# A change to a kernel

A Trainium2 kernel in Tile for eight cores. Each change is traced through the code before it is run; then its result is given, and at the end why.

## The inputs

From the reference program:

~~~python
kernel_name = 'mk_flamingo_gated_d1_seqx_r4_38a899'
~~~

The reference program's inputs, by name, type and shape, before any split over the cores:

~~~text
x: bfloat16 [8, 256, 256]
ctx_512: bfloat16 [8, 256, 128]
g_xattn: bfloat16 [1]
g_ffn: bfloat16 [1]
L0_xattn_Wq: bfloat16 [256, 256]
L0_xattn_bq: bfloat16 [256]
L0_xattn_Wk: bfloat16 [128, 256]
L0_xattn_bk: bfloat16 [256]
L0_xattn_Wv: bfloat16 [128, 256]
L0_xattn_bv: bfloat16 [256]
L0_xattn_Wo: bfloat16 [256, 256]
L0_xattn_bo: bfloat16 [256]
L0_ffn_w1: bfloat16 [8, 256, 704]
L0_ffn_w3: bfloat16 [8, 256, 704]
L0_ffn_w2: bfloat16 [8, 704, 256]
~~~

## The kernel

This version passes the check below.

~~~python
from concourse import bass, mybir
from concourse.libnrt import ArmIdentity, get_dma_mask_from_physical
BF = mybir.dt.bfloat16
F32 = mybir.dt.float32
ALU = mybir.AluOpType
ACT = mybir.ActivationFunctionType
AX = mybir.AxisListType
GROUPS = [list(range(8))]
EIGHT = ("core_a", "core_b", "hbm")
PLACE = {a.logical: a.pa for a in (ArmIdentity(k, n=128) for k in range(128))}
LIMIT = 78.0
EPS_ROOTS = (0.050537109375, 0.00244140625)
def split_mask(mask, n):
    engines = [k for k in range(16) if mask >> k & 1]
    return [sum(1 << k for k in engines[i::n]) for i in range(n)]
def input_shard_spec():
    return {
        "x": (EIGHT, None, None),
        "ctx_512": (EIGHT, None, None),
        "L0_ffn_w1": (EIGHT, None, None),
        "L0_ffn_w3": (EIGHT, None, None),
        "L0_ffn_w2": (EIGHT, None, None),
    }
def kernel(tc, ins, outs):
    nc = tc.nc
    with (
        tc.sbuf_pool(name="const", bufs=1) as cp,
        tc.sbuf_pool(name="work", bufs=2) as wp,
        tc.sbuf_pool(name="pt", bufs=8) as ptp,
        tc.psum_pool(name="ps_s", bufs=2) as pss,
        tc.psum_pool(name="ps_m", bufs=4) as psm,
    ):
        with tc.manual_schedule():
            body(tc, nc, ins, outs[0], cp, wp, ptp, pss, psm)
def body(tc, nc, ins, out, cp, wp, ptp, pss, psm):
    xcr = cp.tile([128, 2, 257], BF, name="xcr")
    rsr = cp.tile([128, 2], F32, name="rsr")
    every = cp.tile([128, 2, 8, 256], BF, name="every")
    safe_all = cp.tile([16, 8, 4], BF, name="safe_all")
    xcr_x = cp.tile([128, 2, 257], BF, name="xcr_x")
    rsr_x = cp.tile([128, 2], F32, name="rsr_x")
    every_x = cp.tile([128, 2, 8, 256], BF, name="every_x")
    brow = cp.tile([128, 2, 16, 32], BF, name="brow")
    nc.vector.memset(brow[:], 0.0)
    ones = cp.tile([128, 256], BF, name="ones")
    nc.vector.memset(ones[:], 1.0)
    zeros = cp.tile([128, 272], BF, name="zeros")
    nc.vector.memset(zeros[:], 0.0)
    wk_pad = cp.tile([128, 16, 32], BF, name="wk_pad")
    nc.vector.memset(wk_pad[:, :, 16:32], 0.0)
    wq_pad = cp.tile([128, 2, 16, 32], BF, name="wq_pad")
    nc.vector.memset(wq_pad[:, :, :, 16:32], 0.0)
    member = cp.tile([128, 4], BF, name="member")
    nc.vector.memset(member[:], 0.0)
    for j in range(4):
        nc.vector.memset(member[32 * j:32 * j + 32, j:j + 1], 1.0)
    bv_row = cp.tile([128, 256], BF, name="bv_row")
    nc.vector.memset(bv_row[:], 0.0)
    wo = cp.tile([128, 3, 256], BF, name="wo")
    nc.vector.memset(wo[:, 2, :], 0.0)
    wo_c = cp.tile([128, 3, 259], BF, name="wo_c")
    nc.vector.memset(wo_c[:, :, 0:2], 0.0)
    wo_sum = cp.tile([128, 3], F32, name="wo_sum")
    wo_mean = cp.tile([128, 3], F32, name="wo_mean")
    xm = cp.tile([128, 2, 259], BF, name="xm")
    for k, root in enumerate(EPS_ROOTS):
        nc.gpsimd.memset(xm[:, :, k:k + 1], root)
    v_aug = cp.tile([128, 2, 16, 17], BF, name="v_aug")
    nc.vector.memset(v_aug[:, :, :, 16:17], 1.0)
    x_sb = cp.tile([128, 2, 256], BF, name="x_sb")
    x_in = ins["x"][0, :, :].rearrange("(p t) d -> t p d", t=2)
    nc.sync.dma_start(out=x_sb[:, 0, :], in_=x_in[0])
    ctx_sb = cp.tile([128, 2, 128], BF, name="ctx_sb")
    nc.scalar.dma_start(out=ctx_sb[:], in_=ins["ctx_512"][0, :, :].rearrange("(p k) c -> p k c", k=2))
    wk_sb = cp.tile([128, 256], BF, name="wk_sb")
    nc.sync.dma_start(out=wk_sb[:], in_=ins["L0_xattn_Wk"][:, :])
    wq_sb = cp.tile([128, 2, 256], BF, name="wq_sb")
    nc.scalar.dma_start(out=wq_sb[:], in_=ins["L0_xattn_Wq"][:, :].rearrange("(k p) c -> p k c", p=128))
    nc.scalar.preload_act_table(ACT.Exp)
    nc.sync.dma_start(out=x_sb[:, 1, :], in_=x_in[1])
    g_sb = cp.tile([128, 2], BF, name="g_sb")
    nc.sync.dma_start(out=g_sb[:, 0:1], in_=ins["g_xattn"][:].unsqueeze(0).partition_broadcast(128))
    nc.sync.dma_start(out=g_sb[:, 1:2], in_=ins["g_ffn"][:].unsqueeze(0).partition_broadcast(128))
    wv_sb = cp.tile([128, 256], BF, name="wv_sb")
    nc.sync.dma_start(out=wv_sb[:], in_=ins["L0_xattn_Wv"][:, :])
    nc.sync.dma_start(out=bv_row[0:1, :], in_=ins["L0_xattn_bv"][:].unsqueeze(0))
    nc.sync.dma_start(out=wo[0:1, 2, :], in_=ins["L0_xattn_bo"][:].unsqueeze(0))
    for k in range(2):
        nc.sync.dma_start(out=wo[:, k, :], in_=ins["L0_xattn_Wo"][k * 128:k * 128 + 128, :])
    w1_sb = cp.tile([128, 2, 768], BF, name="w1_sb")
    w3_sb = cp.tile([128, 2, 768], BF, name="w3_sb")
    w2_sb = cp.tile([128, 6, 256], BF, name="w2_sb")
    nc.sync.dma_start(out=w1_sb[:, :, 0:704], in_=ins["L0_ffn_w1"][0, :, :].rearrange("(k p) f -> p k f", p=128))
    for k in range(2):
        nc.sync.dma_start(out=w3_sb[:, k, 0:704], in_=ins["L0_ffn_w3"][0, k * 128:k * 128 + 128, :])
    nc.sync.dma_start(out=w2_sb[:, 0:5, :], in_=ins["L0_ffn_w2"][0, 0:640, :].rearrange("(k p) f -> p k f", p=128))
    nc.sync.dma_start(out=w2_sb[0:64, 5, :], in_=ins["L0_ffn_w2"][0, 640:704, :])
    mhalf = cp.tile([128, 1], F32, name="mhalf")
    nc.gpsimd.memset(mhalf[:], -0.5)
    for i, b in ((1, "L0_xattn_bk"), (0, "L0_xattn_bq")):
        nc.gpsimd.dma_start(out=brow[0:1, i, :, 0:16], in_=ins[b][:].unsqueeze(0).rearrange("o (h i) -> o h i", i=16))
    ident = cp.tile([128, 128], BF, name="ident")
    nc.gpsimd.affine_select(
        out=ident[:], in_=ones[:, 0:128], compare_op=ALU.is_equal, fill=0.0, base=0,
        pattern=[[-1, 128]], channel_multiplier=1,
    )
    tg = cp.tile([128, 2], F32, name="tg")
    warm = psm.tile([128, 256], F32, name="warm", tag="m")
    def warm_up(n):
        for _ in range(n):
            nc.tensor.matmul(warm[:], lhsT=ones[:, 0:128], rhs=ones[:], start=True, stop=True)
    def turn(src, dst, evac, wide=False):
        n = src.shape[1] // 128
        if wide:
            ps = pss.tile([128, 2048], BF, name="ps_t", tag="s")[:, 0:n * 128].rearrange("p (k c) -> p k c", k=n)
        else:
            ps = psm.tile([128, n, 128], BF, name="ps_t", tag="m")
        for k in range(n):
            nc.tensor.transpose(ps[:, k, :], src[:, k * 128:(k + 1) * 128], ident[:])
        evac(out=dst, in_=ps[:, :, :])
    def power(rs):
        nc.gpsimd.tensor_tensor(out=rs[:], in0=rs[:], in1=mhalf[:], op=ALU.pow)
    def rstd(var, name, eps, engine=nc.gpsimd):
        rs = wp.tile([128, 1], F32, name=name)
        engine.tensor_scalar(out=rs[:], in0=var, scalar1=eps, scalar2=None, op0=ALU.add)
        power(rs)
        return rs
    ctxT = cp.tile([128, 2, 128], BF, name="ctxT")
    kT = cp.tile([128, 4, 256], BF, name="kT")
    km = cp.tile([128, 4], F32, name="km")
    km4 = cp.tile([128, 4, 4], BF, name="km4")
    qTs = [cp.tile([128, 4, 128], BF, name=f"qT{t}") for t in range(2)]
    safes = [cp.tile([128, 1], F32, name=f"safe{g}") for g in range(4)]
    mvs = [cp.tile([128, 2], F32, name=f"mv{t}") for t in range(2)]
    xnTs = [cp.tile([128, 2, 128], BF, name=f"xnT{t}") for t in range(2)]
    wk_l = wk_pad[:].rearrange("p h i -> p (h i)")
    wq_l = wq_pad[:].rearrange("p k h i -> p k (h i)")
    b_l = brow[:].rearrange("p b h i -> p b (h i)")
    V, A = nc.vector.tensor_copy, nc.scalar.copy
    def stats(t):
        st = wp.tile([128, 6], F32, name="st")
        nc.vector.bn_stats(out=st[:], in_=x_sb[:, t, :])
        nc.vector.bn_aggr(out=mvs[t][:], in_=st[:])
    def normed(t, rs, engine=nc.vector):
        xn = wp.tile([128, 256], BF, name="xn")
        engine.tensor_scalar(out=xn[:], in0=x_sb[:, t, :], scalar1=mvs[t][:, 0:1], scalar2=rs[:], op0=ALU.subtract, op1=ALU.mult)
        return xn
    def bias(ps, b, c, n):
        nc.tensor.matmul(ps, lhsT=b_l[:, b, c * 128:(c + 1) * 128], rhs=ones[:, 0:n], start=True, stop=False)
    def idle(ps, n):
        for _ in range(n):
            nc.tensor.matmul(ps, lhsT=zeros[:, 0:128], rhs=ones[:, 0:ps.shape[1]], start=False, stop=False)
    def key(ps, c):
        nc.tensor.matmul(ps, lhsT=wk_l[:, c * 128:(c + 1) * 128], rhs=ctxT[:], start=False, stop=True)
    def query(ps, t, c):
        for k in range(2):
            nc.tensor.matmul(ps, lhsT=wq_l[:, k, c * 128:(c + 1) * 128], rhs=xnTs[t][:, k, :], start=False, stop=(k == 1))
    def bound_keys(c, n, src):
        nc.vector.tensor_reduce(out=km[:, c:c + n], in_=src, axis=AX.X, op=ALU.max, apply_absolute_value=True)
        nc.gpsimd.tensor_tensor(
            out=km4[:, c:c + n, :], in0=km[:, c:c + n].unsqueeze(2).to_broadcast([128, n, 4]),
            in1=member[:].unsqueeze(1).to_broadcast([128, n, 4]), op=ALU.mult,
        )
    def largest(qm, src):
        nc.vector.tensor_reduce(out=qm, in_=src, axis=AX.X, op=ALU.max, apply_absolute_value=True)
    def bound(c2, qm, b_ps):
        for cc in range(2):
            nc.tensor.matmul(
                b_ps[:, 4 * cc:4 * cc + 4], lhsT=qm[:, cc:cc + 1].to_broadcast([128, 128]), rhs=km4[:, 2 * c2 + cc, :],
                start=True, stop=True,
            )
    def judge(g, b_ps, limit):
        ok = wp.tile([128, 8], F32, name="ok")
        nc.vector.tensor_scalar(
            out=ok[:], in0=b_ps, scalar1=limit, scalar2=None, op0=ALU.is_le, op1=ALU.min, accum_out=safes[g][:],
        )
    def rest(ps, n):
        for _ in range(n):
            nc.tensor.matmul(ps, lhsT=zeros[:, 0:128], rhs=zeros[:, 0:ps.free_size()], start=True, stop=True)
    def queries(t, c2):
        ps = psm.tile([128, 264], F32, name="q_ps", tag="m")
        for cc in range(2):
            q = ps[:, cc * 128:cc * 128 + 128]
            bias(q, 0, c2 * 2 + cc, 128)
            query(q, t, c2 * 2 + cc)
        return ps
    def largest_queries(ps):
        qm = wp.tile([128, 2], BF, name="qm")
        largest(qm[:], ps[:, 0:256].rearrange("p (c q) -> p c q", c=2))
        return qm
    def judge_queries(t, c2, ps):
        judge(2 * t + c2, ps[:, 256:264], 4.0 * LIMIT)
    def keep_queries(t, c2, ps, scale=1.0, engine=nc.vector):
        engine.tensor_scalar(
            out=qTs[t][:, c2 * 2:c2 * 2 + 2, :], in0=ps[:, 0:256].rearrange("p (c q) -> p c q", c=2),
            scalar1=scale, scalar2=0.25, op0=ALU.mult, op1=ALU.mult,
        )
    def value_tile():
        return psm.tile([128, 2, 256], F32, name="ps_v", tag="m")
    def values(ps, k):
        nc.tensor.matmul(ps[:, k, :], lhsT=ctxT[:, k, :], rhs=wv_sb[:], start=True, stop=False)
        nc.tensor.matmul(ps[:, k, :], lhsT=ones[:, 0:128], rhs=bv_row[:], start=False, stop=True)
    def keep_values(ps, k):
        nc.vector.tensor_copy(out=v_aug[:, k, :, 0:16], in_=ps[:, k, :].rearrange("p (h i) -> p h i", i=16))
    pts = {}
    o_pss = {}
    ycs = {}
    oTs = {}
    rls = {}
    def scores_in(n, shift=None, between=None):
        t, c2, jp = n // 4, n // 2 % 2, n % 2
        s_ps = pss.tile([128, 2, 2, 2, 128], F32, name="s_ps", tag="s")
        if shift is not None:
            for jj in range(2):
                j = jp * 2 + jj
                for cc in range(2):
                    nc.tensor.matmul(
                        s_ps[:, jj, cc, :, :], lhsT=minus[32 * j:32 * j + 16, :],
                        rhs=shift[32 * j:32 * j + 16, c2 * 2 + cc, :].unsqueeze(1).to_broadcast([16, 2, 128]),
                        start=(cc == 0), stop=False,
                    )
        for cc in range(2):
            if between is not None and cc == 1:
                between()
            for kc in range(2):
                for jj in range(2):
                    j, c = jp * 2 + jj, c2 * 2 + cc
                    nc.tensor.matmul(
                        s_ps[:, jj, cc, kc, :],
                        lhsT=kT[32 * j:32 * j + 16, c, kc * 128:(kc + 1) * 128],
                        rhs=qTs[t][32 * j:32 * j + 16, c, :],
                        start=(shift is None), stop=(shift is None or (cc == 1 and kc == 1)),
                    )
        return s_ps
    def scores_out(n, s_ps, shift=None):
        t, c2 = n // 4, n // 2 % 2
        pt = ptp.tile([128, 2, 2, 2, 128], BF, name="pt")
        if n < 4 and shift is None:
            nc.scalar.activation(out=pt[:], in_=s_ps[:], func=ACT.Exp, scale=safes[n // 2][:])
        else:
            nc.scalar.activation(out=pt[:], in_=s_ps[:], func=ACT.Exp)
        pts[n] = pt
    def scores(n, shift=None):
        scores_out(n, scores_in(n, shift), shift)
    def open_sum(t, c2):
        o_pss[t, c2] = psm.tile([128, 8, 17], F32, name="o_ps", tag="m")[:, :, :]
    def start_sum(t, c2, extra=0):
        if (t, c2) not in o_pss:
            open_sum(t, c2)
        for k in range(1 + extra):
            nc.tensor.matmul(o_pss[t, c2], lhsT=zeros[:, 0:128], rhs=zeros[:, 0:136], start=(k == 0), stop=False)
    def weighted(n, extra=0):
        t, c2, jp = n // 4, n // 2 % 2, n % 2
        o_ps = o_pss[t, c2]
        for _ in range(extra):
            nc.tensor.matmul(o_ps, lhsT=zeros[:, 0:128], rhs=zeros[:, 0:136], start=False, stop=False)
        for jj in range(2):
            for cc in range(2):
                h = cc * 4 + jp * 2 + jj
                for kc in range(2):
                    nc.tensor.matmul(
                        o_ps[:, h, :], lhsT=pts[n][:, jj, cc, kc, :], rhs=v_aug[:, kc, c2 * 8 + h, :],
                        start=False, stop=(jp == 1 and jj == 1 and cc == 1 and kc == 1),
                    )
    ons = {}
    def reciprocals(t, c2):
        if c2 == 0:
            oTs[t] = wp.tile([128, 2, 128], BF, name="oT")
            ons[t] = wp.tile([128, 16, 16], BF, name="on")
        rls[t, c2] = wp.tile([128, 8], F32, name="rl")
        nc.vector.reciprocal(out=rls[t, c2][:], in_=o_pss[t, c2][:, :, 16])
    def divide(t, c2):
        nc.vector.tensor_tensor(
            out=ons[t][:, c2 * 8:c2 * 8 + 8, :], in0=o_pss[t, c2][:, :, 0:16],
            in1=rls[t, c2][:].unsqueeze(2).to_broadcast([128, 8, 16]), op=ALU.mult,
        )
    def turn_o(t, c0, n, wide=False):
        turn(ons[t][:].rearrange("p h i -> p (h i)")[:, c0 * 128:(c0 + n) * 128], oTs[t][:, c0:c0 + n, :], V, wide)
    def turn_half(t, c2, back=None):
        if back is None:
            back = pss.tile([128, 2048], BF, name="back_ps", tag="s")[:, 0:128]
        nc.tensor.transpose(back, ons[t][:, c2 * 8:c2 * 8 + 8, :].rearrange("p h i -> p (h i)"), ident[:])
        nc.vector.tensor_copy(out=oTs[t][:, c2, :], in_=back)
    def sum_wo(k, n):
        nc.vector.tensor_reduce(out=wo_sum[:, k:k + n], in_=wo[:, k:k + n, :], axis=AX.X, op=ALU.add)
    def average_wo(k, n, engine):
        engine.tensor_scalar(
            out=wo_mean[:, k:k + n], in0=wo_sum[:, k:k + n], scalar1=1.0 / 256.0, scalar2=None, op0=ALU.mult,
        )
    def centre_wo(k, engine=nc.vector):
        engine.tensor_scalar(
            out=wo_c[:, k, 2:258], in0=wo[:, k, :], scalar1=wo_mean[:, k:k + 1], scalar2=tg[:, 0:1],
            op0=ALU.subtract, op1=ALU.mult,
        )
    def centred_bias(t):
        ycs[t] = psm.tile([128, 259], F32, name="yc_ps", tag="m")
        nc.tensor.matmul(ycs[t][:], lhsT=ident[:], rhs=xm[:, t, :], start=True, stop=False)
        nc.tensor.matmul(ycs[t][:], lhsT=ones[:, 0:128], rhs=wo_c[:, 2, :], start=False, stop=False)
    def centred(t, c2):
        nc.tensor.matmul(ycs[t][:], lhsT=oTs[t][:, c2, :], rhs=wo_c[:, c2, :], start=False, stop=(c2 == 1))
    def send(src, to, sem):
        return cc_.remote_dma_broadcast_einops(to, src, remote_sem=sem, rearrange="R (S i) d -> S (R i) d")
    def send_xc(t, to, sem):
        xc = wp.tile([128, 257], BF, name="xc")
        nc.scalar.copy(out=xc[:], in_=ycs[t][:, 2:259])
        return send(xc[:], to[:, t, :], sem), xc
    def add_mean(xcm):
        x2 = wp.tile([128, 256], BF, name="x2")
        nc.vector.tensor_tensor(out=x2[:], in0=xcm[:, 0:256], in1=xcm[:, 256:257].to_broadcast([128, 256]), op=ALU.add)
        return x2[:]
    def squares(t):
        sq = wp.tile([128, 258], BF, name="sq")
        rs = wp.tile([128, 1], F32, name="rsf")
        nc.scalar.activation(out=sq[:], in_=ycs[t][:, 0:258], func=ACT.Square, scale=1.0 / 16.0, accum_out=rs[:])
        return rs
    def gate(rs):
        scal = wp.tile([128, 1], F32, name="scal")
        nc.vector.tensor_tensor(out=scal[:], in0=rs, in1=tg[:, 1:2], op=ALU.mult)
        return scal
    def ffn_up(ps, w, xT, lo, hi):
        for f in range(lo, hi):
            for k in range(2):
                nc.tensor.matmul(
                    ps(f), lhsT=w[:, k, f * 128:f * 128 + 128], rhs=xT[:, k, :], start=(k == 0), stop=(k == 1),
                )
    def wide_ps():
        p = pss.tile([128, 1024], F32, name="u_ps", tag="s")
        return lambda f, n=1: p[:, f * 128:(f + n) * 128]
    def part_ps(f0, n0):
        p = psm.tile([128, n0 * 128], F32, name="g_ps", tag="m")
        return lambda f, n=1: p[:, (f - f0) * 128:(f - f0 + n) * 128]
    def turn_ps():
        return psm.tile([128, 2, 128], BF, name="turn_ps", tag="m")
    def ffn_norm(xc, rs):
        xs = wp.tile([128, 256], BF, name="xs")
        nc.vector.tensor_scalar(out=xs[:], in0=xc[:, 0:256], scalar1=rs, scalar2=None, op0=ALU.mult)
        return xs
    def ffn_turn(xs, evac, name):
        ps = turn_ps()
        xT = wp.tile([128, 2, 128], BF, name=name)
        for k in range(2):
            nc.tensor.transpose(ps[:, k, :], xs[:, k * 128:k * 128 + 128], ident[:])
        evac(out=xT[:], in_=ps[:])
        return xT
    def ffn_keep(u_sb, u, f, n, evac):
        evac(out=u_sb[:, f:f + n, :].rearrange("p f c -> p (f c)"), in_=u(f, n))
    def ffn_silu(g, f, n=2):
        sg = wp.tile([128, n * 128], BF, name=f"sg{n}", bufs=4 // n + 1)
        nc.scalar.activation(out=sg[:], in_=g(f, n), func=ACT.Silu)
        return sg
    def ffn_act(hT, sg, u, f, n=2):
        nc.vector.tensor_tensor(out=hT[:, f:f + n, :].rearrange("p f c -> p (f c)"), in0=sg[:], in1=u, op=ALU.mult)
    def ffn_down(f_ps, hT, lo, hi):
        for f in range(lo, hi):
            nc.tensor.matmul(f_ps, lhsT=hT[:, f, :], rhs=w2_sb[:, f, :], start=(f == 0), stop=(f == 5))
    def ffn_out(x2, f_ps, scal):
        res = wp.tile([128, 256], BF, name="res")
        nc.vector.scalar_tensor_tensor(out=res[:], in0=f_ps, scalar=scal[:], in1=x2, op0=ALU.mult, op1=ALU.add)
        return res
    out_t = out[:, :, :].rearrange("b (p t) d -> t p b d", t=2)
    def keep_own(t, res, queue):
        queue.dma_start(out=out_t[t][0:16].rearrange("i b d -> b i d"), in_=res[:])
    def send_home(t, res, sems):
        for arm in tc.SwitchCoreId([mybir.EngineType.Pool, mybir.EngineType.SP], n=128):
            me = arm.logical % 8
            first = arm.logical - me
            home = PLACE[first]
            assert all(PLACE[first + r].die_id == home.die_id for r in range(4))
            if me > 0:
                sem = sems[0] if me < 4 else sems[-1]
                cc_.remote_dma_fused([
                    bass.RemoteDMATransfer(
                        dma_engine_mask=mask,
                        srcs=[res[b * 16:(b + 1) * 16, :]],
                        dsts=[bass.Dst(every[me * 16:(me + 1) * 16, t, b, :], rid=arm.pa.rid, pnc=home.pnc, write_sem=sem.sem)],
                    )
                    for b, mask in enumerate(split_mask(get_dma_mask_from_physical(arm.pa.phys, home.phys), 8))
                ])
            else:
                for sem, lo, hi, stores in (
                    (sems[0], 1, 4, ((1, 4),)), (sems[1], 4, 8, ((4, 6), (6, 8))),
                ):
                    cc_.wait_inc(sem, sum(
                        get_dma_mask_from_physical(PLACE[first + r].phys, home.phys).bit_count() for r in range(lo, hi)
                    ), acquire=[every[lo * 16:hi * 16, t, :, :]])
                    for a, b in stores:
                        nc.sync.dma_start(out=out_t[t][a * 16:b * 16], in_=every[a * 16:b * 16, t, :, :])
    warm_up(8)
    stats(0)
    rs0 = rstd(mvs[0][:, 1:2], "rs", 1e-5, nc.vector)
    turn(ctx_sb[:].rearrange("p k c -> p (k c)"), ctxT[:], A)
    nc.vector.tensor_copy(out=wk_pad[:, :, 0:16], in_=wk_sb[:].rearrange("p (h i) -> p h i", i=16))
    k0 = [pss.tile([128, 1024], F32, name="k0_ps", tag="s") for c in range(2)]
    for c in range(2):
        bias(k0[c][:, 0:256], 1, c, 256)
    nc.gpsimd.tensor_copy(out=wq_pad[:, :, :, 0:16], in_=wq_sb[:].rearrange("p k (h i) -> p k h i", i=16))
    for c in range(2):
        key(k0[c][:, 0:256], c)
        nc.scalar.copy(out=kT[:, c, :], in_=k0[c][:, 0:256])
    xn0 = normed(0, rs0)
    stats(1)
    rs1 = rstd(mvs[1][:, 1:2], "rs", 1e-5)
    turn(xn0[:], xnTs[0][:], V)
    q00 = [psm.tile([128, 128], F32, name="q00_ps", tag="m") for c in range(2)]
    twin = psm.tile([128, 264], F32, name="twin_ps", tag="m")
    bias(twin[:, 0:128], 0, 0, 128)
    for c in range(2):
        bias(q00[c][:], 0, c, 128)
    query(twin[:, 0:128], 0, 0)
    bias(twin[:, 128:256], 0, 1, 128)
    query(twin[:, 128:256], 0, 1)
    for c in range(2):
        query(q00[c][:], 0, c)
    bound_keys(0, 2, kT[:, 0:2, :])
    qm00 = largest_queries(twin)
    nc.scalar.activation(out=tg[:], in_=g_sb[:], func=ACT.Tanh)
    for c in range(2):
        nc.scalar.mul(out=qTs[0][:, c, :], in_=q00[c][:], mul=0.25)
    with tc.collective(replica_groups=GROUPS, shared_outs=[xcr[:], rsr[:], every[:], safe_all[:]], sems=9) as cc_:
        k1 = psm.tile([128, 2, 256], F32, name="k1_ps", tag="m")
        for c in range(2):
            bias(k1[:, c, :], 1, c + 2, 256)
            key(k1[:, c, :], c + 2)
        nc.scalar.copy(out=kT[:, 2:4, :], in_=k1[:])
        bound(0, qm00, twin[:, 256:264])
        s0 = scores_in(0)
        xn1 = normed(1, rs1)
        judge(0, twin[:, 256:264], 4.0 * LIMIT)
        scores_out(0, s0)
        turn(xn1[:], xnTs[1][:], V)
        q01 = queries(0, 1)
        scores(1)
        bound_keys(2, 2, kT[:, 2:4, :])
        keep_queries(0, 1, q01)
        qm01 = largest_queries(q01)
        q10 = queries(1, 0)
        qm10 = largest_queries(q10)
        s2 = scores_in(2)
        bound(1, qm01, q01[:, 256:264])
        judge_queries(0, 1, q01)
        scores_out(2, s2)
        v_ps = value_tile()
        values(v_ps, 0)
        bound(0, qm10, q10[:, 256:264])
        judge_queries(1, 0, q10)
        keep_queries(1, 0, q10, safes[2][:])
        values(v_ps, 1)
        for k in range(2):
            keep_values(v_ps, k)
        for t in range(2):
            nc.gpsimd.tensor_scalar(out=xm[:, t, 2:258], in0=x_sb[:, t, :], scalar1=mvs[t][:, 0:1], scalar2=None, op0=ALU.subtract)
            nc.gpsimd.tensor_copy(out=xm[:, t, 258:259], in_=mvs[t][:, 0:1])
        nc.gpsimd.memset(w2_sb[64:128, 5, :], 0.0)
        for w in (w1_sb, w3_sb):
            nc.gpsimd.memset(w[:, :, 704:768], 0.0)
        scores(3)
        open_sum(0, 0)
        q11 = queries(1, 1)
        qm11 = largest_queries(q11)
        sum_wo(0, 2)
        average_wo(0, 2, nc.gpsimd)
        centre_wo(0, nc.gpsimd)
        rest(o_pss[0, 0], 4)
        scores(4)
        start_sum(0, 0, 2)
        weighted(0)
        bound(1, qm11, q11[:, 256:264])
        judge_queries(1, 1, q11)
        keep_queries(1, 1, q11, safes[3][:])
        sum_wo(2, 1)
        scores(5)
        weighted(1)
        start_sum(0, 1)
        weighted(2)
        reciprocals(0, 0)
        average_wo(2, 1, nc.vector)
        divide(0, 0)
        centre_wo(2)
        scores(6)
        weighted(3)
        back = psm.tile([128, 2, 128], BF, name="ps_t", tag="m")
        reciprocals(0, 1)
        divide(0, 1)
        turn_half(0, 0, back[:, 0, :])
        centre_wo(1)
        scores(7)
        nc.gpsimd.tensor_tensor(
            out=wo_c[:, :, 258], in0=wo_mean[:], in1=tg[:, 0:1].to_broadcast([128, 3]), op=ALU.mult,
        )
        safe4 = cp.tile([128, 4], BF, name="safe4")
        for g in range(4):
            nc.gpsimd.tensor_copy(out=safe4[:, g:g + 1], in_=safes[g][:])
        isafe = cc_.remote_dma_broadcast_einops(safe_all[:], safe4[0:16, :], remote_sem=cc_.sems[2], repeat="R p f -> S p R f")
        centred_bias(0)
        turn_half(0, 1, back[:, 1, :])
        centred(0, 0)
        start_sum(1, 0)
        weighted(4)
        start_sum(1, 1)
        centred(0, 1)
        weighted(5)
        reciprocals(1, 0)
        divide(1, 0)
        weighted(6)
        weighted(7)
        ia, xcA = send_xc(0, xcr, cc_.sems[0])
        rsA = squares(0)
        power(rsA)
        ra = send(rsA[:], rsr[:, 0:1], cc_.sems[7])
        reciprocals(1, 1)
        divide(1, 1)
        centred_bias(1)
        idle(ycs[1][:, 0:128], 1)
        turn_half(1, 0)
        nc.scalar.preload_act_table(ACT.Silu)
        turn_half(1, 1)
        cc_.wait_inc(cc_.sems[0], ia, acquire=[xcr[:, 0, :]])
        xTA = ffn_turn(xcr[:, 0, :], V, "xT")
        centred(1, 0)
        centred(1, 1)
        cc_.wait_inc(cc_.sems[7], ra, acquire=[rsr[:, 0:1]])
        xsA = ffn_norm(xcr[:, 0, :], rsr[:, 0:1])
        ja, xcB = send_xc(1, xcr, cc_.sems[1])
        rsB = squares(1)
        power(rsB)
        rb = send(rsB[:], rsr[:, 1:2], cc_.sems[8])
        cc_.wait_inc(cc_.sems[2], isafe, acquire=[safe_all[:]])
        unsafe = cp.tile([1, 1], mybir.dt.int32, name="unsafe")
        least = cp.tile([1, 1], F32, name="least")
        nc.vector.tensor_reduce(out=least[:], in_=safe_all[0:1, :, :].rearrange("p r f -> p (r f)"), axis=AX.X, op=ALU.min)
        nc.vector.tensor_scalar(out=unsafe[:], in0=least[:], scalar1=0.5, scalar2=None, op0=ALU.is_lt)
        uA, uB = wide_ps(), wide_ps()
        ffn_up(uA, w3_sb, xTA, 0, 3)
        xsTA = ffn_turn(xsA[:], V, "xsT")
        ffn_up(uA, w3_sb, xTA, 3, 6)
        gA = {f: part_ps(f, 2) for f in (0, 2, 4)}
        sgA, sgB = {}, {}
        hTA = wp.tile([128, 6, 128], BF, name="hT")
        hTB = wp.tile([128, 6, 128], BF, name="hT")
        for f in (0, 2, 4):
            ffn_up(gA[f], w1_sb, xsTA, f, f + 2)
            sgA[f] = ffn_silu(gA[f], f)
            if f == 0:
                cc_.wait_inc(cc_.sems[1], ja, acquire=[xcr[:, 1, :]])
                xTB = ffn_turn(xcr[:, 1, :], V, "xT")
        cc_.wait_inc(cc_.sems[8], rb, acquire=[rsr[:, 1:2]])
        xsB = ffn_norm(xcr[:, 1, :], rsr[:, 1:2])
        fA = psm.tile([128, 256], F32, name="f_ps", tag="m")[:]
        ffn_up(uB, w3_sb, xTB, 0, 4)
        xsTB = ffn_turn(xsB[:], A, "xsT")
        ffn_up(uB, w3_sb, xTB, 4, 6)
        for f in (0, 2):
            ffn_act(hTA, sgA[f], uA(f, 2), f)
        u_sb = wp.tile([128, 6, 128], BF, name="u_sb")
        for f in (0, 2):
            ffn_keep(u_sb, uB, f, 2, A)
        ffn_act(hTA, sgA[4], uA(4, 2), 4)
        x2A, x2B = (add_mean(xcr[:, t, :]) for t in range(2))
        scalA, scalB = gate(rsr[:, 0:1]), gate(rsr[:, 1:2])
        gB = {f: part_ps(f, 2) for f in (0, 2)}
        gB4 = wide_ps()
        ffn_down(fA, hTA, 0, 3)
        ffn_up(gB[0], w1_sb, xsTB, 0, 2)
        sgB[0] = ffn_silu(gB[0], 0)
        ffn_keep(u_sb, uB, 4, 2, A)
        keptB = lambda f, n: u_sb[:, f:f + n, :].rearrange("p f c -> p (f c)")
        ffn_act(hTB, sgB[0], keptB(0, 2), 0)
        ffn_up(gB[2], w1_sb, xsTB, 2, 4)
        ffn_down(fA, hTA, 3, 6)
        sgB[2] = ffn_silu(gB[2], 2)
        ffn_up(lambda f: gB4(f - 4), w1_sb, xsTB, 4, 6)
        for f in (4, 5):
            sgB[f] = ffn_silu(gB4, f - 4, 1)
        for sent in (xcA, xcB, rsA, rsB, safe4):
            nc.gpsimd.memset(sent[0:1, 0:1], 0.0)
        resA = ffn_out(x2A, fA, scalA)
        keep_own(0, resA, nc.sync)
        send_home(0, resA, cc_.sems[3:5])
        fB = wide_ps()(0, 2)
        for f, n in ((0, 2), (2, 2), (4, 1), (5, 1)):
            if f > 0:
                ffn_act(hTB, sgB[f], keptB(f, n), f, n)
            ffn_down(fB, hTB, f, f + n)
        resB = ffn_out(x2B, fB, scalB)
        send_home(1, resB, cc_.sems[5:7])
        keep_own(1, resB, nc.gpsimd)
    _, (flag,) = nc.values_load_multi_w_load_instructions(
        unsafe[:],
        engines=[mybir.EngineType.PE, mybir.EngineType.Activation, mybir.EngineType.DVE, mybir.EngineType.Pool, mybir.EngineType.SP],
        min_val=0, max_val=1,
    )
    with tc.If(flag > 0):
        with tc.collective(replica_groups=GROUPS, shared_outs=[xcr_x[:], rsr_x[:], every_x[:]], sems=4) as cc_:
            minus = cp.tile([128, 128], BF, name="minus")
            nc.vector.memset(minus[:], -1.0)
            for c2 in range(2):
                keep_queries(1, c2, queries(1, c2))
            incs = []
            for t in range(2):
                mrep = wp.tile([128, 2, 2, 2, 2, 32], BF, name="mrep")
                nc.vector.memset(mrep[:], 0.0)
                for c2 in range(2):
                    for jp in range(2):
                        s_ps = pss.tile([128, 2, 2, 256], F32, name="sq_ps", tag="s")
                        for jj in range(2):
                            j = jp * 2 + jj
                            for cc in range(2):
                                nc.tensor.matmul(
                                    s_ps[:, jj, cc, :], lhsT=qTs[t][32 * j:32 * j + 16, c2 * 2 + cc, :],
                                    rhs=kT[32 * j:32 * j + 16, c2 * 2 + cc, :], start=True, stop=True,
                                )
                        m = wp.tile([128, 2, 2], F32, name="m")
                        nc.vector.tensor_reduce(out=m[:], in_=s_ps[:], axis=AX.X, op=ALU.max)
                        for cc in range(2):
                            nc.vector.tensor_scalar(
                                out=mrep[:, c2, cc, jp, :, 0:16], in0=m[:, :, cc].unsqueeze(2).to_broadcast([128, 2, 16]),
                                scalar1=1.0 / 16.0, scalar2=None, op0=ALU.mult,
                            )
                mT = wp.tile([128, 4, 128], BF, name="mT")
                turn(mrep[:].rearrange("p a b c d i -> p (a b c d i)"), mT[:], V)
                for c2 in range(2):
                    open_sum(t, c2)
                for n in range(4 * t, 4 * t + 4):
                    scores(n, mT)
                    if n % 2 == 0:
                        start_sum(t, n // 2 % 2)
                    weighted(n)
                for c2 in range(2):
                    reciprocals(t, c2)
                    divide(t, c2)
                turn_o(t, 0, 2)
                centred_bias(t)
                for c2 in range(2):
                    centred(t, c2)
                inc = send_xc(t, xcr_x, cc_.sems[t])[0]
                rs = squares(t)
                power(rs)
                incs.append(inc + send(rs[:], rsr_x[:, t:t + 1], cc_.sems[t]))
            for t in range(2):
                cc_.wait_inc(cc_.sems[t], incs[t], acquire=[xcr_x[:, t, :], rsr_x[:, t:t + 1]])
                scal = gate(rsr_x[:, t:t + 1])
                xT = ffn_turn(xcr_x[:, t, :], V, "xT")
                xsT = ffn_turn(ffn_norm(xcr_x[:, t, :], rsr_x[:, t:t + 1])[:], V, "xsT")
                hT = wp.tile([128, 6, 128], BF, name="hT")
                f_ps = psm.tile([128, 256], F32, name="f_ps", tag="m")[:]
                g, u = wide_ps(), wide_ps()
                ffn_up(g, w1_sb, xsT, 0, 6)
                ffn_up(u, w3_sb, xT, 0, 6)
                for f in (0, 2, 4):
                    ffn_act(hT, ffn_silu(g, f), u(f, 2), f)
                    ffn_down(f_ps, hT, f, f + 2)
                res = ffn_out(add_mean(xcr_x[:, t, :]), f_ps, scal)
                inc = cc_.remote_dma_broadcast_einops(
                    every_x[:, t, :, :], res[:], remote_sem=cc_.sems[2 + t], repeat="R (b i) d -> S (R i) b d", sizes={"b": 8},
                )
                cc_.wait_inc(cc_.sems[2 + t], inc, acquire=[every_x[:, t, :, :]])
                nc.scalar.dma_start(out=out_t[t], in_=every_x[:, t, :, :])
~~~

## The check

Each version is built for the chip and then run in the instruction-level simulator with its race detector on. The run must end, and the outputs must be finite and agree with the reference within bounds. A version can fail by a data race, a semaphore race, a deadlock, NaN or inf, wrong values, a read of memory that it has not written, or a refusal by the build. The simulator fills memory that was never written with NaN and refuses most reads of bytes that still belong to an earlier tile. Tile gives a tile its slot at its first write; tiles of one tag take their slots in the order in which the code first writes them, while other ready work may be reordered; a deadlock over slots is found when the kernel is built.

## Change 1, to the kernel above

~~~diff
--- before.py
+++ after.py
@@ -281,8 +281,15 @@
             back = pss.tile([128, 2048], BF, name="back_ps", tag="s")[:, 0:128]
         nc.tensor.transpose(back, ons[t][:, c2 * 8:c2 * 8 + 8, :].rearrange("p h i -> p (h i)"), ident[:])
         nc.vector.tensor_copy(out=oTs[t][:, c2, :], in_=back)
-    def sum_wo(k, n):
-        nc.vector.tensor_reduce(out=wo_sum[:, k:k + n], in_=wo[:, k:k + n, :], axis=AX.X, op=ALU.add)
+    def fold_wo():
+        src = wo
+        for n in (128, 64, 32):
+            half = wp.tile([128, 3, n], F32, name=f"half{n}", bufs=1)
+            nc.gpsimd.tensor_tensor(out=half[:], in0=src[:, :, 0:n], in1=src[:, :, n:2 * n], op=ALU.add)
+            src = half
+        return src
+    def sum_wo(half):
+        nc.vector.tensor_reduce(out=wo_sum[:], in_=half[:], axis=AX.X, op=ALU.add)
     def average_wo(k, n, engine):
         engine.tensor_scalar(
             out=wo_mean[:, k:k + n], in0=wo_sum[:, k:k + n], scalar1=1.0 / 256.0, scalar2=None, op0=ALU.mult,
@@ -300,9 +307,9 @@
         nc.tensor.matmul(ycs[t][:], lhsT=oTs[t][:, c2, :], rhs=wo_c[:, c2, :], start=False, stop=(c2 == 1))
     def send(src, to, sem):
         return cc_.remote_dma_broadcast_einops(to, src, remote_sem=sem, rearrange="R (S i) d -> S (R i) d")
-    def send_xc(t, to, sem):
+    def send_xc(t, to, sem, evac):
         xc = wp.tile([128, 257], BF, name="xc")
-        nc.scalar.copy(out=xc[:], in_=ycs[t][:, 2:259])
+        evac(out=xc[:], in_=ycs[t][:, 2:259])
         return send(xc[:], to[:, t, :], sem), xc
     def add_mean(xcm):
         x2 = wp.tile([128, 256], BF, name="x2")
@@ -430,7 +437,11 @@
         turn(xn1[:], xnTs[1][:], V)
         q01 = queries(0, 1)
         scores(1)
+        for t in range(2):
+            nc.gpsimd.tensor_scalar(out=xm[:, t, 2:258], in0=x_sb[:, t, :], scalar1=mvs[t][:, 0:1], scalar2=None, op0=ALU.subtract)
+            nc.gpsimd.tensor_copy(out=xm[:, t, 258:259], in_=mvs[t][:, 0:1])
         bound_keys(2, 2, kT[:, 2:4, :])
+        half = fold_wo()
         keep_queries(0, 1, q01)
         qm01 = largest_queries(q01)
         q10 = queries(1, 0)
@@ -447,9 +458,6 @@
         values(v_ps, 1)
         for k in range(2):
             keep_values(v_ps, k)
-        for t in range(2):
-            nc.gpsimd.tensor_scalar(out=xm[:, t, 2:258], in0=x_sb[:, t, :], scalar1=mvs[t][:, 0:1], scalar2=None, op0=ALU.subtract)
-            nc.gpsimd.tensor_copy(out=xm[:, t, 258:259], in_=mvs[t][:, 0:1])
         nc.gpsimd.memset(w2_sb[64:128, 5, :], 0.0)
         for w in (w1_sb, w3_sb):
             nc.gpsimd.memset(w[:, :, 704:768], 0.0)
@@ -457,33 +465,32 @@
         open_sum(0, 0)
         q11 = queries(1, 1)
         qm11 = largest_queries(q11)
-        sum_wo(0, 2)
-        average_wo(0, 2, nc.gpsimd)
-        centre_wo(0, nc.gpsimd)
+        sum_wo(half)
+        average_wo(0, 3, nc.gpsimd)
+        for k in range(2):
+            centre_wo(k, nc.gpsimd)
         rest(o_pss[0, 0], 4)
         scores(4)
-        start_sum(0, 0, 2)
+        start_sum(0, 0)
         weighted(0)
         bound(1, qm11, q11[:, 256:264])
         judge_queries(1, 1, q11)
         keep_queries(1, 1, q11, safes[3][:])
-        sum_wo(2, 1)
+        weighted(1)
         scores(5)
-        weighted(1)
         start_sum(0, 1)
         weighted(2)
         reciprocals(0, 0)
-        average_wo(2, 1, nc.vector)
         divide(0, 0)
-        centre_wo(2)
+        weighted(3)
         scores(6)
-        weighted(3)
         back = psm.tile([128, 2, 128], BF, name="ps_t", tag="m")
         reciprocals(0, 1)
+        turn_half(0, 0, back[:, 0, :])
         divide(0, 1)
-        turn_half(0, 0, back[:, 0, :])
-        centre_wo(1)
-        scores(7)
+        centre_wo(2)
+        centred_bias(0)
+        scores_out(7, scores_in(7, None, lambda: turn_half(0, 1, back[:, 1, :])))
         nc.gpsimd.tensor_tensor(
             out=wo_c[:, :, 258], in0=wo_mean[:], in1=tg[:, 0:1].to_broadcast([128, 3]), op=ALU.mult,
         )
@@ -491,19 +498,17 @@
         for g in range(4):
             nc.gpsimd.tensor_copy(out=safe4[:, g:g + 1], in_=safes[g][:])
         isafe = cc_.remote_dma_broadcast_einops(safe_all[:], safe4[0:16, :], remote_sem=cc_.sems[2], repeat="R p f -> S p R f")
-        centred_bias(0)
-        turn_half(0, 1, back[:, 1, :])
-        centred(0, 0)
-        start_sum(1, 0)
+        for c2 in range(2):
+            centred(0, c2)
+        ia, xcA = send_xc(0, xcr, cc_.sems[0], V)
+        start_sum(1, 0, 1)
         weighted(4)
-        start_sum(1, 1)
-        centred(0, 1)
+        start_sum(1, 1, 1)
         weighted(5)
         reciprocals(1, 0)
         divide(1, 0)
         weighted(6)
         weighted(7)
-        ia, xcA = send_xc(0, xcr, cc_.sems[0])
         rsA = squares(0)
         power(rsA)
         ra = send(rsA[:], rsr[:, 0:1], cc_.sems[7])
@@ -520,7 +525,7 @@
         centred(1, 1)
         cc_.wait_inc(cc_.sems[7], ra, acquire=[rsr[:, 0:1]])
         xsA = ffn_norm(xcr[:, 0, :], rsr[:, 0:1])
-        ja, xcB = send_xc(1, xcr, cc_.sems[1])
+        ja, xcB = send_xc(1, xcr, cc_.sems[1], A)
         rsB = squares(1)
         power(rsB)
         rb = send(rsB[:], rsr[:, 1:2], cc_.sems[8])
@@ -565,8 +570,8 @@
         ffn_keep(u_sb, uB, 4, 2, A)
         keptB = lambda f, n: u_sb[:, f:f + n, :].rearrange("p f c -> p (f c)")
         ffn_act(hTB, sgB[0], keptB(0, 2), 0)
+        ffn_down(fA, hTA, 3, 6)
         ffn_up(gB[2], w1_sb, xsTB, 2, 4)
-        ffn_down(fA, hTA, 3, 6)
         sgB[2] = ffn_silu(gB[2], 2)
         ffn_up(lambda f: gB4(f - 4), w1_sb, xsTB, 4, 6)
         for f in (4, 5):
@@ -632,7 +637,7 @@
                 centred_bias(t)
                 for c2 in range(2):
                     centred(t, c2)
-                inc = send_xc(t, xcr_x, cc_.sems[t])[0]
+                inc = send_xc(t, xcr_x, cc_.sems[t], A)[0]
                 rs = squares(t)
                 power(rs)
                 incs.append(inc + send(rs[:], rsr_x[:, t:t + 1], cc_.sems[t]))
~~~

### Trace

1. Hunks in order.
 - `sum_wo(k, n)` becomes `fold_wo()` plus `sum_wo(half)`. New tags half128, half64 and half32 in `wp`, bufs=1, F32 [128,3,n].
 - `send_xc` takes an `evac`.
 - The two `xm` loops move up to just after `scores(1)`, and `half = fold_wo()` follows `bound_keys(2, 2, ...)`.
 - `average_wo(0, 3, nc.gpsimd)` now covers all three blocks. `centre_wo` for 0 and 1 goes to GpSimd.
 - `start_sum(0, 0, 2)` loses its extras. `weighted(1)` and `weighted(3)` move ahead of `scores(5)` and `scores(6)`.
 - `turn_half(0, 0)` moves ahead of `divide(0, 1)`. `centre_wo(2)` and `centred_bias(0)` go ahead of scores 7, and `turn_half(0, 1)` runs inside them.
 - `centred(0, 0..1)` and `send_xc(0, ..., V)` move ahead of `start_sum(1, 0, 1)`.
 - The other sends pass `A`.
 - `ffn_down(fA, hTA, 3, 6)` goes ahead of `ffn_up(gB[2], ...)`.

2. `fold_wo`, run by hand. Trip n=128: in0 = wo[:, :, 0:128], in1 = wo[:, :, 128:256], out [128,3,128] F32. Trip n=64: half128[:, :, 0:64] plus [:, :, 64:128]. Trip n=32: half64 halves into [128,3,32].
 Are all of wo's bytes written? Blocks 0 and 1 come from the two DMAs. Block 2 comes from `nc.vector.memset(wo[:, 2, :], 0.0)` and the row-0 DMA of bo. Yes. All operands are in SBUF, so the rule in the Trainium skill's PSUM page that GpSimd cannot access PSUM is not touched. Growth is 3*(128+64+32)*4 = 2688 bytes per partition, which is small. Each half tag is allocated once, so bufs=1 cannot block.

3. `sum_wo(half)` reduces [128,3,32] along X into wo_sum [128,3] F32; the shapes agree. `average_wo(0, 3, nc.gpsimd)` writes wo_mean[:, 0:3] before any `centre_wo`. The mean of 256 elements is the folded sum times 1/256, the same value as before up to rounding, and in F32.

4. `xm` moved earlier: its inputs are x_sb and mvs[t]. mvs[1] is written by `stats(1)` well before, and columns 0:2 of xm by `nc.gpsimd.memset(xm[:, :, k:k + 1], root)`. Nothing reads xm earlier than `centred_bias(0)`, so the move closes cleanly.

5. `weighted(1)` before `scores(5)`: pts[1] was produced by `scores(1)`. `weighted(3)` before `scores(6)`: pts[3] comes from `scores(3)`. o_pss[0,0] is opened by `start_sum(0, 0)` with start=True at k=0, and o_pss[0,1] by `start_sum(0, 1)` before `weighted(2)`. The dropped and added extras multiply zeros by zeros, so no value moves.

6. Do the "m" slots (four) form a cycle? First writes from that region on run q11, o(0,0), o(0,1), back, yc0, o(1,0), o(1,1), yc1.
 - yc0 can take the slot q11 frees after `keep_queries(1, 1, q11, ...)`, emitted earlier.
 - o(1,0) takes o(0,0)'s slot after `divide(0, 0)`.
 - o(1,1) takes o(0,1)'s after `divide(0, 1)`.
 - yc1 takes back's after the copy in `turn_half(0, 1, ...)`.
 Every release is emitted before the write that needs it. On the "s" tag, scores 7 reuses the slot of scores 5, freed by its Exp. No deadlock appears.

7. `turn_half(0, 0)` ahead of `divide(0, 1)`: the transpose reads ons[0][:, 0:8, :], written by `divide(0, 0)`. The later divide writes heads 8:16, so the data is right. `turn_half(0, 1)` inside `scores_in(7)` reads heads 8:16 after `divide(0, 1)`. Its target `back[:, 1, :]` is in a psm tile, not in s_ps, so it clears no bits of the open scores. The first half of back has by then only to be copied out, and nothing accumulates there.

8. Now `centred_bias(0)`. Its second matmul is `rhs=wo_c[:, 2, :]`, that is columns 0 to 258 of block 2. Who has written them by then?
 - Columns 0:2: `nc.vector.memset(wo_c[:, :, 0:2], 0.0)`.
 - Columns 2:258: `centre_wo(2)`, the line just before, on the vector engine.
 - Column 258: the only writer in the code is the `nc.gpsimd.tensor_tensor(out=wo_c[:, :, 258], ...)`.

9. Where does that writer stand? In the new order: `centre_wo(2)`, `centred_bias(0)`, `scores_out(7, scores_in(7, ...))`, and only then the context line `nc.gpsimd.tensor_tensor(` for column 258. Before the change `centred_bias(0)` stood below that line, after `isafe`. The diff removed it there and added it above. So the read of wo_c[:, 2, 258] now precedes its first write in the code.

10. Could the dependency tracking still put the write first? Dependencies are drawn from access history in the order the code issues accesses. The matmul finds no earlier writer of column 258, and the GpSimd write becomes a write after that read, so it must wait for the matmul. On every schedule the matmul therefore reads 128 partitions of column 258 before anything is stored there. The tile comes from `cp` with bufs=1 and one call, so no earlier content of it exists.

11. Consequence: the value feeds output column 258 of ycs[0], the mean column. It would go on into xc via `ycs[t][:, 2:259]` and into x2 through `add_mean`. Unwritten bytes are NaN in the simulator, so the read cannot pass unnoticed either as a read or as a number. `centred(0, c2)` reads wo_c[:, 0..1, 258] after the GpSimd write, so only block 2 is exposed. `centred_bias(1)` comes later and is fine.

12. Remaining places.
 - `send_xc(0, xcr, ..., V)` calls `nc.vector.tensor_copy` from PSUM to BF SBUF, which is legal. `squares(0)` on the scalar engine reads the same bank; Tile serializes two engines on one bank.
 - `ia` is still bound before `cc_.wait_inc(cc_.sems[0], ia, ...)`; semaphore counts are unchanged.
 - `ffn_down(fA, hTA, 3, 6)` needs hTA[:, 3:6], written by `ffn_act(hTA, sgA[2], ...)` and `ffn_act(hTA, sgA[4], ...)`, both emitted earlier.
 - The conditional branch passes `A` and is otherwise unchanged.

13. Weighing: slots, semaphores and shapes all close. One fault is certain on every schedule: `centred_bias(0)` reads wo_c[:, 2, 258] before its only writer. The forecast is a read of memory never written, with NaN in the mean column as the form in which it may otherwise be reported.

Verdict before the run: it reads memory that it has not written, or goes out of bounds (chance of passing: 3 in 100).

### Result

The version read memory that it had not written, or went out of bounds.

~~~text
concourse.bass_interp.WorkerFailure: Worker process crashed during simulation: 1 (exit code 1), 2 (exit code 1), 3 (exit code 1), 4 (exit code 1), 5 (exit code 1), 6 (exit code 1), 7 (exit code 1), 8 (exit code 1)
Worker 1 raised RuntimeError: Attempt to read data for sbuf tensor wo_c_138 (id: 21) accessed memory that's partially uninitialized
(The other workers' errors are in this exception's `raised`, and on stderr.)
~~~

## Trying a fix

Step 9 found this fault. The message's `wo_c_138` (id 21) is `wo_c`; "partially uninitialized" fits column 258 of block 2, read by `centred_bias(0)` before its writer. Workers 1 to 8 crashed; worker 1's error is the one shown. The write must precede that call.

~~~diff
--- before.py
+++ after.py
@@ -490,9 +490,9 @@
         divide(0, 1)
         centre_wo(2)
-        centred_bias(0)
-        scores_out(7, scores_in(7, None, lambda: turn_half(0, 1, back[:, 1, :])))
         nc.gpsimd.tensor_tensor(
             out=wo_c[:, :, 258], in0=wo_mean[:], in1=tg[:, 0:1].to_broadcast([128, 3]), op=ALU.mult,
         )
+        centred_bias(0)
+        scores_out(7, scores_in(7, None, lambda: turn_half(0, 1, back[:, 1, :])))
         safe4 = cp.tile([128, 4], BF, name="safe4")
         for g in range(4):
~~~

`wo_mean[:, 0:3]` and `tg` are written earlier, so the moved product fills column 258 of all three blocks before `centred_bias(0)`. The GpSimd write waits for no later matmul, and no tile or count is added. With q11, o(0,0), o(0,1) and `back` in the four "m" slots, `ycs[0]` can follow q11. The main risk is a second fault in the reordered stretch that the early stop hid. Chance of passing: 92 in 100.

The patched version passed the check.

The run confirms that the fault is closed and that no second one lay behind it in this check; the patched version was not run on a chip. The patch cures the fault: `centred_bias(0)` now waits for the real column. It gives up no part of the change, and the matmul gains only the wait that its data needs. Any place between `average_wo(0, 3, nc.gpsimd)` and that call would supply the value. No hunk was tested alone.

## Why change 1 failed

The deciding rule comes from the code and from Tile's tracking in program order: a write issued after a read waits for that read, so no schedule fills the column in time. Before the change the writer stood above `centred_bias(0)`, and that order alone protected the read.

A chip would be harmed (not run): the matmul would sum whatever bytes the column held over 128 partitions into the mean column of `ycs[0]`, which `send_xc` ships and `add_mean` adds to every element.

The trace in hindsight. Step 9 decided the case, by comparing the place of `centred_bias(0)` with the only writer of column 258, and step 10 made it certain on every schedule. The recounts in steps 2 and 8 hold: 3*(128+64+32)*4 = 2688 bytes, and columns 0:2 plus 2:258 make 258 of 259. Step 1 speaks of two `xm` loops where the diff moves one loop of two trips. The result settles that the uninitialized read itself is reported, which step 11 had left open beside NaN. The build reached simulation, so step 6's finding of no slot deadlock holds. The patched version leaves the fold, the reordered sums and the vector evacuation of `send_xc(0, ...)` as they were, so together they pass this check.

To carry over. When a consumer is moved up past other statements, list the writers that supply each column it reads, including a lone trailing column filled by a separate instruction on another engine, and check that each is still issued before it.
